# Macaron block: feed-forward pass, 16-head rotary attention, second feed-forward pass

A Trainium2 kernel in raw Bass, and a series of changes to it. Each change is traced through the code, then its result is given.

The kernel runs a layer-normed feed-forward pass with ternary weights and GELU over four 512-token chunks, then 16-head rotary attention in 32 steps (eight head pairs times four query chunks), then a second feed-forward pass. Each engine has its own hand-written queue inside one block. The tensor queue writes the eight PSUM banks, scalar evaluates GELU, squares and exponentials, vector computes statistics, row maxima and updates, gpsimd handles scales and biases, and sync and gpsimd move rows by DMA. Queries and keys are split into three bfloat16 parts, and the row maxima are scattered into extra rows of `QT` that stand against ones rows of `KT`. Banks and SBUF buffers are reused many times, and only counting semaphores order one engine's reads against another's writes.

## The inputs

The reference program's inputs, by name, type and shape:

~~~text
L0_attn_x: float32 [1, 2048, 128]
L0_attn_wq: float32 [128, 128]
L0_attn_bq: float32 [128]
L0_attn_wk: float32 [128, 128]
L0_attn_bk: float32 [128]
L0_attn_wv: float32 [128, 128]
L0_attn_bv: float32 [128]
L0_attn_wo: float32 [128, 128]
L0_attn_bo: float32 [128]
L0_ffn_W_fc: float32 [512, 128]
L0_ffn_ln_w: float32 [512]
L0_ffn_ln_b: float32 [512]
L0_ffn_W_proj: float32 [128, 512]
~~~

## The kernel

This version passes the check below. Parts that the changes do not touch are left out, as marked.

~~~python
from contextlib import ExitStack
import numpy as np
import concourse.bass as bass
from concourse import mybir
F32 = mybir.dt.float32
BF16 = mybir.dt.bfloat16
ALU = mybir.AluOpType
ACT = mybir.ActivationFunctionType
AX = mybir.AxisListType
P = 128
S = 2048
D = 128
H = 512
NH = 16
HD = D // NH
NT = S // P
CT = 4
NC = NT // CT
CS = CT * P
KH = H // P
LN_EPS = 1e-5
ABS_EPS = 1e-6
Q_PART = (0, 1, 0, 1, 2, 0)
K_PART = (0, 1, 1, 0, 0, 2)
HR = 64
R_QK = len(Q_PART) * HD
R_ALL = R_QK + 3
PAIRS = NH // 2
SCALE = float(1.0 / np.sqrt(np.float32(HD)))
VW = 2 * HD
VCOLS = NH * VW + 32 - VW
A_STEP = CT * NC
B_STEP = 2 * NT
QH = CS // 2
PV_LAG = 2
LEAD_FIRST = 34
LEAD = 25
LEAD_STEP = 48
CUTS_FIRST = 11
FILL_FROM = 8
PRING = 16
NG = NC * PAIRS
UNITS = NG * A_STEP
TOP_AT = 1
CUT_AT = 3
REC_AT = 6
OUT_AT = 2
ROW_DMAS = 4
OD_DMAS = 4
TURNS = ((0, 0), (1, 0), (0, 1), (1, 1), (0, 2), (0, 3), (1, 2), (1, 3))
ORDER = [(g, q, kb) for g, kb in TURNS for q in range(CT)]
ORDER += [(g, u % CT, u // CT) for g in range(2, NG) for u in range(A_STEP)]
LAST_OF = [max(n for n, (of, _, _) in enumerate(ORDER) if of == g) for g in range(NG)]
WIDE_FROM = (2 * (UNITS - LEAD) + 3) // 4 * 4
WIDE = 5
WIDE_OUT_AT = 6
LATE = {(NG - 2, 19): ("O", 0), (NG - 2, 23): ("O", 1), (NG - 2, 31): ("O", 2),
        (NG - 1, 11): ("F", 0), (NG - 1, 15): ("F", 1), (NG - 1, 23): ("F", 2), (NG - 1, 27): ("H", 0)}
WARM = 7
W_DMAS = 9
QK_SEQ = ("K0", "Q0", "K1", "K2", "K3")
UNIT_SEQ = (("K0", 0), ("K0", 1), ("Q0", 0), ("Q0", 1), ("K1", 0), ("K1", 1), ("K2", 0), ("Q1", 0),
            ("K2", 1), ("Q1", 1), ("K3", 0), ("K3", 1), ("Q2", 0), ("Q2", 1), ("Q3", 0), ("Q3", 1))
UNIT_BANK = (3, 2, 3, 2, 2, 3, 7, 4, 5, 6, 4, 6, 7, 4, 6, 7)
XT_BANK = (2, 3, 2, 3, 2, 3, 6, 7)
V_BANK = (4, 5, 5, 5)
PLACE_SEQ = (("K0", 0), ("Q0", 0), ("K0", 1), ("Q0", 1), ("K1", 0), ("K1", 1), ("K2", 0), ("K2", 1), ("K3", 0), ("K3", 1))
PLACE_BANK = (4, 6, 4, 6, 4, 6, 4, 6, 4, 6)
PARTS = 3
Q_STEPS = 3
Q_DMAS = len(Q_PART)
C_EXP = 3
C_ONE = 1
C_RING = PRING // 2
# ... lines 75 to 82 left out
def macaron(nc, x, wq, bq, wk, bk, wv, bv, wo, bo, w_fc, ln_w, ln_b, w_proj, out):
    rope_dram = nc.inline_tensor(rope_tables(), name="rope_tables").ap()
    q_dram = nc.dram_tensor("q_bounce", [NC - 1, P, 3, CS], BF16, kind="Internal").ap()
    k_dram = nc.dram_tensor("part_bounce", [len(QK_SEQ), P // 2, 3, CS], BF16, kind="Internal").ap()
    ones_dram = nc.inline_tensor(np.full((3, PAIRS // 2, S // 2), 0x3F803F80, np.uint32).view(np.float32), name="ones_rows").ap()
    recip_dram = nc.dram_tensor("recip_bounce", [NC - 1, P, CS // HD], F32, kind="Internal").ap()
    with ExitStack() as ctx:
        def sb(name, shape, dt=F32):
            return ctx.enter_context(nc.sbuf_tensor(name, shape, dt))
        def sem(name):
            return ctx.enter_context(nc.semaphore(name))
        ps = ctx.enter_context(nc.psum_tensor("ps", [P, 8, 512], F32))
        psb = ps[:, :, :].bitcast(BF16)
        FC, TP = 0, 7
        PR = (4, 6)
        TB, MB, WB = 4, 5, 6
        A0, EXP, PO = 0, (4, 5, 7), 6
        X = sb("X", [P, NT, D])
        X1 = sb("X1", [P, NT, D])
        X2 = sb("X2", [P, NT, D])
        Y = X1
        XB = sb("XB", [P, NT, D])
# ... lines 105 to 108 left out
        XT = ring[:, 2 * KH + 2:2 * KH + 4, :]
# ... lines 110 to 142 left out
        WT = sb("WT", [P, 2, D])
        WQK = sb("WQK", [P, 2, 2, D])
# ... lines 145 to 158 left out
        KT = sb("KT", [P, PAIRS, S], BF16)
        QT = sb("QT", [P, PAIRS, S], BF16)
        XF = QT[:, 0:2, :].rearrange("p j n -> p (j n)").bitcast(F32)
        OT = X[:, :, :].rearrange("p t d -> p (t d)")
        OD = rope[:, :, 0:2 * CS].rearrange("p k (c n) -> p c k n", c=2)
# ... lines 164 to 201 left out
        ln_ve = sem("ln_ve")
        ln_rs = sem("ln_rs")
        xn_ready = sem("xn_ready")
        xt_done = sem("xt_done")
        xt_ready = sem("xt_ready")
        fc_ready = sem("fc_ready")
        h_ready = sem("h_ready")
        s_ready = sem("s_ready")
        sq_ready = sem("sq_ready")
        hid_used = sem("hid_used")
        h_var = sem("h_var")
        h_rs = sem("h_rs")
        pr_ready = sem("pr_ready")
        x1_ready = sem("x1_ready")
        x2_ready = sem("x2_ready")
        xb_ready = sem("xb_ready")
        x2_bias = sem("x2_bias")
        v_set = sem("v_set")
        unit_ready = sem("unit_ready")
# ... lines 221 to 250 left out
        od_rec = sem("od_rec")
        rec_out = sem("rec_out")
        rec_in = sem("rec_in")
        ot_ready = sem("ot_ready")
        turned = sem("turned")
        taken = sem("taken")
        o_ready = sem("o_ready")
        y_ready = sem("y_ready")
        y_out = sem("y_out")
        block = ctx.enter_context(nc.Block())
        def row_slots(h, j, c, a):
            to = QT[HR * h + R_QK:HR * h + R_ALL, j, c * CS:(c + 1) * CS]
            return to.rearrange("r (q a n) -> r q a n", q=CT, a=4)[:, :, a, :]
        def sum_rows(h, kind, half, g):
            j, c = g % PAIRS, g // PAIRS
            r, to = 64 * h + 32 * half + HD * kind, 64 * h + HD * j
            if kind and c < NC - 1:
                n = HD // 2
                return (dense[to + n * half:to + n * (half + 1), c % 2, :],
                        outT[r:r + 1, g % 2, :].rearrange("r (x n) -> r x n", x=n))
            return (OD[to:to + HD, c % 2, kind, half * QH:(half + 1) * QH], outT[r:r + HD, g % 2, :])
        def q_slots(h, c, r):
            at = q_dram[c - 1].rearrange("(j h d) s n -> h d j s n", h=2, d=HD)
            return QT[HR * h + HD * r:HR * h + HD * (r + 1), :, c * CS:(c + 1) * CS], at[h][:, :, Q_PART[r], :]
        def half_slots(h, s, r):
            n, c = "QK".index(QK_SEQ[s][0]), int(QK_SEQ[s][1])
            at = k_dram[s].rearrange("(j h d) s n -> h d j s n", h=2, d=HD)
            return ((QT, KT)[n][HR * h + HD * r:HR * h + HD * (r + 1), PAIRS // 2:PAIRS, c * CS:(c + 1) * CS],
                    at[h][:, :, (Q_PART, K_PART)[n][r], :])
        def unit_bank(x, k):
            return UNIT_BANK[UNIT_SEQ.index((x, k))]
        def unit_emptied(x, k):
            before = UNIT_SEQ[:UNIT_SEQ.index((x, k)) + 1]
            if x in QK_SEQ:
                return unit_turned, sum(y in QK_SEQ for y, _ in before)
            return unit_kept, sum(y not in QK_SEQ for y, _ in before)
        def place_emptied(x, par):
            return place_ev, PLACE_SEQ.index((x, par)) + 1
        def place_bank(x, par):
            return PLACE_BANK[PLACE_SEQ.index((x, par))]
        def fc_bank(n, k):
            return FC + ((n * KH + k) % 2 if n < NC else k)
        def hid_of(n):
            return hid[n % 2 if n < NC else 0]
        def late_tiles(bank):
            return ps[:, bank, :].rearrange("p (t d) -> p t d", t=CT)
        def o_tiles(c):
            return late_tiles(A0 + c % 2 if c < NC - 1 else TP)
        def f_tiles(c):
            return late_tiles((A0 + 1, A0, A0 + 1, FC + 1)[c])
        def exp_bank(n):
            if n < WIDE_FROM:
                return EXP[n % C_EXP]
            i = (n - WIDE_FROM) % WIDE
            return EXP[(WIDE_FROM + i) % C_EXP] if i < C_EXP else A0 + i - 1
        def chunk(t, c):
            return t[:, bass.ds(c * CT, CT), :]
        @block.sync
        def _(sp):
            tokens = x.rearrange("a (t p) d -> p (a t) d", p=P)
            sp.dma_start(wfc_n[:, :, :], w_fc.rearrange("(k p) d -> p k d", p=P)).then_inc(wf_in, 16)
            sp.dma_start(X[:, 0:CT, :], tokens[:, 0:CT, :]).then_inc(x0_in, 16)
            sp.dma_start(wpj_n[:, :], w_proj).then_inc(wp_in, 16)
            sp.dma_start(X[:, CT:NT, :], tokens[:, CT:NT, :]).then_inc(x_in, 16)
            sp.wait_ge(x_in, 16)
            sp.wait_ge(w_in, 16 * W_DMAS)
            for n in range(2):
                sp.dma_start(rope[:, n, :], rope_dram[:, n, :]).then_inc(rope_in, 16)
            for h in range(2):
                sp.dma_start(KT[HR * h + R_QK:HR * h + R_ALL, PAIRS // 2:PAIRS, :].bitcast(F32), ones_dram).then_inc(k_ones_in, 16)
            def rows(g):
                j, c = g % PAIRS, g // PAIRS
                sp.wait_ge(rows_ready, g + 1)
                for a in range(4):
                    sp.dma_start(row_slots(0, j, c, a), mrow[32 * a:32 * a + 3 * CT, g % 2, :])\
                        .then_inc(m_in[0][j], 16)
            def sums(g):
                sp.wait_ge(po_free, g + C_ONE + 1)
                if g >= 2 * PAIRS and g % PAIRS == 0:
                    sp.wait_ge(ot_ready, g // PAIRS - 1)
                for kind in range(2):
                    for half in range(2):
                        to, at = sum_rows(0, kind, half, g)
                        sp.dma_start(to, at).then_inc(o_out[0][g % 2], 16)
            def spread(c):
                sp.wait_ge(od_rec, c + 1)
                sp.dma_start(recip_dram[c], dense[:, c % 2, :]).then_inc(rec_out, 16)
                sp.wait_ge(rec_out, 16 * (c + 1))
                whole = recip_dram[c].rearrange("(g s) n -> g (s n)", s=HD)
                sp.dma_start(OD[:, c % 2, 1, :], whole.unsqueeze(1).broadcast_to([NH, HD, CS])).then_inc(rec_in, 16)
            def q_bounce(c):
                sp.wait_ge(q_step, 7 * c)
                sp.dma_start(q_dram[c - 1], q_cut[:, :, :]).then_inc(q_out, 16)
            def q_scatter(c, first):
                sp.wait_ge(q_out, 16 * c)
                for r in range(first, first + Q_DMAS // 2):
                    to, at = q_slots(0, c, r)
                    sp.dma_start(to, at).then_inc(q_in[0][c - 1], 16)
            def half_bounce(s):
                sp.wait_ge(cut2, s + 1)
                sp.dma_start(k_dram[s], parts[s % PARTS][P // 2:P, :, :]).then_inc(half_out[s], 16)
            def half_scatter(s):
                sp.wait_ge(half_out[s], 16)
                for r in range(Q_DMAS):
                    to, at = half_slots(0, s, r)
                    sp.dma_start(to, at).then_inc(half_in[0][s], 16)
            half_bounce(0)
            half_bounce(1)
# ... lines 359 to 371 left out
                if g > PAIRS and g % PAIRS == 3:
                    spread(g // PAIRS - 1)
                c = g // Q_STEPS
                if 1 <= c < NC:
                    if g % Q_STEPS == 0:
                        q_bounce(c)
                    else:
                        q_scatter(c, Q_DMAS // 2 * (g % Q_STEPS - 1))
            sums(NG - 1)
            for c in range(NC):
                sp.wait_ge(y_ready, c + 1)
                sp.dma_start(out.rearrange("a (t p) d -> p (a t) d", p=P)[:, c * CT:(c + 1) * CT, :],
                             chunk(Y, c)).then_inc(y_out, 16)
            sp.wait_ge(y_out, 16 * NC)
        @block.gpsimd
        def _(pool):
            g = nc.gpsimd
            for free, credit in ((p_ready, C_EXP), (pv_done, C_RING), (po_free, C_ONE)):
                pool.sem_inc(free, credit)
            g.memset(ident[:, :], 0.0)
            g.memset(identb[:, :], 0.0)
            g.memset(place[:, :, :, :, :], 0.0)
            g.memset(mp[:, :, :], 0.0).then_inc(ident0, 1)
            pool.wait_ge(ident0, 1)
            g.affine_select(out=ident[:, :], in_=ident[:, :], compare_op=ALU.not_equal, fill=1.0, base=0,
                            pattern=[[-1, P]], channel_multiplier=1).then_inc(made, 1)
# ... lines 398 to 404 left out
            g.memset(ones[:, :], 1.0).then_inc(consts, 1)
            pool.wait_ge(made, 2)
            g.tensor_tensor(stacked[:, :], identb[:, 0:32], identb[:, 32:64], ALU.add).then_inc(made, 1)
            g.tensor_tensor(k_ones[:, 0:3], ident[:, R_QK:R_ALL], ident[:, HR + R_QK:HR + R_ALL], ALU.add).then_inc(made, 1)
            pool.wait_ge(made, 4)
            g.tensor_tensor(stacked[:, :], stacked[:, :], identb[:, 64:96], ALU.add).then_inc(made, 1)
            g.tensor_tensor(k_ones[:, 3:4], k_ones[:, 0:1], k_ones[:, 1:2], ALU.add).then_inc(made, 1)
            pool.wait_ge(made, 6)
            g.tensor_tensor(stacked[:, :], stacked[:, :], identb[:, 96:128], ALU.add)
            g.tensor_tensor(k_ones[:, 3:4], k_ones[:, 3:4], k_ones[:, 2:3], ALU.add).then_inc(consts, 1)
            pool.wait_ge(consts, 2)
            def ln_scale(which, c, b):
                n = c + NC * which + 1
                pool.wait_ge(ln_mv, n)
                t = slice(b * CT, (b + 1) * CT)
                g.tensor_tensor(ve[:, t], mv[:, t, 1], eps[:, :], ALU.add).then_inc(ln_ve, 1)
                pool.wait_ge(ln_ve, n)
                g.tensor_tensor(rs[:, t], ve[:, t], half_neg[:, :], ALU.pow).then_inc(ln_rs, 1)
            def residual(p, c):
                g.tensor_tensor(chunk(XB, c), chunk((X, X2)[p], c),
                                halfb[:, :].unsqueeze(1).broadcast_to([P, CT, D]), ALU.add).then_inc(xb_ready, 1)
            def hidden_scale(p, c):
                pool.wait_ge(h_var, c + p * NC + 1)
                g.tensor_tensor(rsh[:, :], var4[:, :], half_neg[:, :], ALU.pow).then_inc(h_rs, 1)
            ln_scale(0, 0, 0)
            g.memset(Vx[:, :, 0:NH * VW].rearrange("p t (h n) -> p t h n", n=VW)[:, :, :, HD:VW], 1.0)
            g.memset(Vx[:, :, NH * VW:VCOLS], 1.0).then_inc(v_set, 1)
            for c in range(1, NC):
                ln_scale(0, c, c)
            pool.wait_ge(wbar_ready, 2)
            for c in range(NC):
                residual(0, c)
            hidden_scale(0, 0)
            ln_scale(1, 0, 0)
            hidden_scale(0, 1)
            ln_scale(1, 1, 1)
            hidden_scale(0, 2)
            ln_scale(1, 2, 2)
            hidden_scale(0, 3)
            ln_scale(1, 3, 3)
            def value_bias(c):
                pool.wait_ge(v_free, c + 1)
                to = Vx[:, c * CT:(c + 1) * CT, 0:NH * VW].rearrange("p t (h n) -> p t h n", n=VW)[:, :, :, 0:HD]
                bias = biasB[:, 2, :].rearrange("p (h n) -> p h n", n=HD).unsqueeze(1).broadcast_to([P, CT, NH, HD])
                g.tensor_tensor(to, to, bias, ALU.add).then_inc(v_biased, 1)
            def half_scatter(s):
                pool.wait_ge(half_out[s], 16)
                for r in range(Q_DMAS):
                    to, at = half_slots(1, s, r)
                    g.dma_start(to, at).then_inc(half_in[1][s], 16)
            def bias_rows(c):
                g.tensor_tensor(chunk(X2, c), chunk(X1, c),
                                biasB[:, 3, :].unsqueeze(1).broadcast_to([P, CT, D]), ALU.add).then_inc(x2_bias, 1)
            def q_piece(c, piece):
                cosine, sine = (rope[:, k, c * CS:(c + 1) * CS] for k in range(2))
                a, b = qraw[:, c - 1, 0, :], qraw[:, c - 1, 1, :]
                done = 7 * (c - 1)
                if piece == 0:
                    pool.wait_ge(unit_kept, 2 * c)
                    g.tensor_tensor(a, a, cosine, ALU.mult).then_inc(q_step, 1)
                    g.tensor_tensor(b, b, sine, ALU.mult).then_inc(q_step, 1)
                elif piece == 1:
                    pool.wait_ge(q_step, done + 2)
                    if c > 1:
                        pool.wait_ge(q_out, 16 * (c - 1))
                    g.tensor_tensor(q_cut[:, 0, :], a, b, ALU.add).then_inc(q_step, 1)
                    g.tensor_tensor(a, a, b, ALU.add).then_inc(q_step, 1)
                else:
                    pool.wait_ge(q_step, done + 4)
                    g.tensor_tensor(q_cut[:, 1, :], a, q_cut[:, 0, :], ALU.subtract).then_inc(q_step, 1)
                    g.tensor_tensor(a, a, q_cut[:, 0, :], ALU.subtract).then_inc(q_step, 1)
                    pool.wait_ge(q_step, done + 6)
                    g.tensor_tensor(q_cut[:, 2, :], a, q_cut[:, 1, :], ALU.subtract).then_inc(q_step, 1)
            def q_scatter(c, first):
                pool.wait_ge(q_out, 16 * c)
                for r in range(first, first + Q_DMAS // 2):
                    to, at = q_slots(1, c, r)
                    g.dma_start(to, at).then_inc(q_in[1][c - 1], 16)
            MSTEPS = 4
            def cut_max(i):
                done = [0]
                def step(ins):
                    done[0] += 1
                    ins.then_inc(m_step, 1)
                    pool.wait_ge(m_step, i * MSTEPS + done[0])
                def by_head(t):
                    return t.rearrange("p (h q) -> p h q", h=2)
# ... lines 492 to 503 left out
            def rows(i):
                j, c = i % PAIRS, i // PAIRS
                pool.wait_ge(rows_ready, i + 1)
                for a in range(4):
                    g.dma_start(row_slots(1, j, c, a), mrow[32 * a + 3 * CT:32 * a + 6 * CT, i % 2, :])\
                        .then_inc(m_in[1][j], 16)
            def sums(i):
                pool.wait_ge(po_free, i + C_ONE + 1)
                if i >= 2 * PAIRS and i % PAIRS == 0:
                    pool.wait_ge(ot_ready, i // PAIRS - 1)
                for kind in range(2):
                    for half in range(2):
                        to, at = sum_rows(1, kind, half, i)
                        g.dma_start(to, at).then_inc(o_out[1][i % 2], 16)
            def divide(c):
                pool.wait_ge(rec_in, 16 * (c + 1))
                g.tensor_tensor(OT[:, c * CS:(c + 1) * CS], OD[:, c % 2, 0, :], OD[:, c % 2, 1, :], ALU.mult)\
                    .then_inc(ot_ready, 1)
# ... lines 522 to 565 left out
        def _(dve):
            v = nc.vector
            def rows_of(src, c, i):
                return src[:, bass.ds(c * CT + i, 1), :].rearrange("p t d -> p (t d)")
            def row_stats(src, c, b):
                for i in range(CT):
                    v.bn_stats(st[:, b * CT + i, :], rows_of(src, c, i))
                dve.drain()
                for i in range(CT):
                    last = v.bn_aggr(mv[:, b * CT + i, :], st[:, b * CT + i, :])
                last.then_inc(ln_mv, 1)
            def norm_rows(which, src, c, b):
                n = c + NC * which
                dve.wait_ge(ln_rs, n + 1)
                if 2 <= n < 2 * NC:
                    dve.wait_ge(xt_done, n - 1)
                for i in range(CT):
                    last = v.tensor_scalar(xl[:, c // 2, c % 2, i, :] if which == 2 else xn[:, n % 2, i, :], rows_of(src, c, i),
                                           mv[:, b * CT + i, 0:1], rs[:, b * CT + i:b * CT + i + 1],
                                           ALU.subtract, ALU.mult)
                last.then_inc(xn_ready, 1)
            natural = (wfc_n[:, :, :].rearrange("p k d -> p (k d)"), wpj_n[:, :])
            def abs_rows(n):
                dve.wait_ge((wf_in, wp_in)[n], 16)
                v.tensor_reduce(asum[:, n:n + 1], natural[n], AX.X, ALU.add, apply_absolute_value=True)\
                    .then_inc(abs_sum, 1)
# ... lines 592 to 630 left out
            v.tensor_copy(biasT[:, :, :], ps[:, MB, 3 * P:4 * P].rearrange("p (n k r) -> p n k r", n=2, k=2)[:, :, :, 0])\
                .then_inc(WpC_ready, 1)
            def add_squares(n):
                for k in range(1, KH):
                    dve.wait_ge(s_ready, n * KH + k + 1)
                    if k == 1 and n >= 2:
                        dve.wait_ge(pr_ready, n - 1)
                    if k > 1:
                        dve.drain()
                    last = v.tensor_tensor(sqsum[:, n % 2, :], sqsum[:, n % 2, :] if k > 1 else sq[:, 0, :], sq[:, k, :],
                                           ALU.add)
                last.then_inc(sq_ready, 1)
            def results(c):
                return ps[:, PR[c]:PR[c] + 2, 0:2 * (D + 2)].rearrange("p b (t n) -> p b t n", t=2)
            def by_bank(t):
                return t.rearrange("p (b t) -> p b t", b=2)
            def variance(n):
                o = results(n % 2)
                dve.wait_ge(pr_ready, n + 1)
                v.tensor_scalar(by_bank(mean2[:, :]), o[:, :, :, D], 2.0 / H, None, ALU.mult)
                v.tensor_scalar(by_bank(var4[:, :]), o[:, :, :, D + 1], 4.0 / H, 4.0 * LN_EPS, ALU.mult, ALU.add)
                dve.drain()
                v.tensor_tensor(msq4[:, :], mean2[:, :], mean2[:, :], ALU.mult)
                dve.drain()
                v.tensor_tensor(var4[:, :], var4[:, :], msq4[:, :], ALU.subtract)
                dve.drain()
                v.tensor_scalar(var4[:, :], var4[:, :], 4.0 * LN_EPS, None, ALU.max).then_inc(h_var, 1)
            def update(n):
                o = results(n % 2)
                p, c = n // NC, n % NC
                dst = (X1, Y)[p]
                dve.wait_ge(xb_ready, n + 1)
                dve.wait_ge(h_rs, n + 1)
                for i in range(CT):
                    last = v.scalar_tensor_tensor(rows_of(dst, c, i), o[:, i // 2, i % 2, 0:D],
                                                  rsh[:, i:i + 1], rows_of(XB, c, i), ALU.mult, ALU.add)
                last.then_inc((x1_ready, y_ready)[p], 1)
            def stats1(c):
                dve.wait_ge(x1_ready, c + 1)
                row_stats(X1, c, c)
            def norm1(c):
                norm_rows(1, X1, c, c)
            def turned_half(x, k):
                s, n, c = QK_SEQ.index(x), "QK".index(x[0]), int(x[1])
                dve.wait_ge(unit_ready, UNIT_SEQ.index((x, k)) + 1)
                if s >= 2:
                    dve.wait_ge(cut2, s - 1)
                v.scalar_tensor_tensor(turn[:, s % 2, k, :], ps[:, unit_bank(x, k), :], biasT[:, n, k:k + 1],
                                       rope[:, k, c * CS:(c + 1) * CS], ALU.add, ALU.mult).then_inc(unit_turned, 1)
            def turned_sum(x):
                s = QK_SEQ.index(x)
                dve.wait_ge(unit_turned, 2 * s + 2)
                v.tensor_tensor(turn[:, s % 2, 0, :], turn[:, s % 2, 0, :], turn[:, s % 2, 1, :], ALU.add)\
                    .then_inc(whole, 1)
            def rest(x):
                s = QK_SEQ.index(x)
                dve.wait_ge(cut0, s + 1)
                v.tensor_tensor(turn[:, s % 2, 1, :], turn[:, s % 2, 0, :], parts[s % PARTS][:, 0, :], ALU.subtract)\
                    .then_inc(rest_ready, 1)
            def last_part(x):
                s = QK_SEQ.index(x)
                dve.wait_ge(cut1, s + 1)
                v.tensor_tensor(parts[s % PARTS][:, 2, :], turn[:, s % 2, 1, :], parts[s % PARTS][:, 1, :], ALU.subtract)\
                    .then_inc(cut2, 1)
            norm_rows(0, X, 2, 2)
            row_stats(X, 3, 3)
            add_squares(0)
            norm_rows(0, X, 3, 3)
            variance(0)
            add_squares(1)
            update(0)
            stats1(0)
            variance(1)
            norm1(0)
            update(1)
            stats1(1)
            dve.wait_ge(rope_in, 32)
            dve.wait_ge(xb_ready, NC)
            turned_half("K0", 0)
            turned_half("K0", 1)
            add_squares(2)
            norm1(1)
            turned_sum("K0")
            variance(2)
            turned_half("Q0", 0)
            rest("K0")
            update(2)
            turned_half("Q0", 1)
            stats1(2)
            turned_sum("Q0")
            add_squares(3)
            rest("Q0")
            last_part("K0")
            variance(3)
            turned_half("K1", 0)
            turned_half("K1", 1)
            update(3)
            turned_sum("K1")
            last_part("Q0")
            stats1(3)
# ... lines 731 to 733 left out
            def row_max(n):
                g, q, kb = ORDER[n]
                bank = A0 + 2 * (n % 2)
                dve.wait_ge(a_ready, n + 1)
                v.tensor_reduce(mh[:, g % 2, :, q, kb], ps[:, bank:bank + 2, :], AX.X, ALU.max)\
                    .then_inc(a_free, 1)
            def whole_max(i):
                dve.wait_ge(a_free, LAST_OF[i] + 1)
                if i:
                    dve.wait_ge(mp_ready, i)
                v.tensor_reduce(top[:, :], mh[:, i % 2, :, :, :].rearrange("p h q n -> p (h q) n"), AX.X, ALU.max)\
                    .then_inc(top_ready, 1)
            def max_rows(i):
                dve.wait_ge(mp_ready, i + 1)
                if i >= 2:
                    for h in range(2):
                        dve.wait_ge(m_in[h][(i - 2) % PAIRS], 16 * ROW_DMAS * ((i - 2) // PAIRS + 1))
                v.transpose(mrow[:, i % 2, :], mp[:, i % 2, :]).then_inc(rows_ready, 1)
            def reciprocals(c):
                for h in range(2):
                    for x in range(2):
                        dve.wait_ge(o_out[h][x], 16 * OD_DMAS * (c + 1) * PAIRS // 2)
                sums = dense[:, c % 2, :] if c < NC - 1 else OD[:, c % 2, 1, :]
                v.reciprocal(sums, sums).then_inc(od_rec, 1)
            for n in range(UNITS):
# ... lines 759 to 769 left out
                if n == 8:
                    turned_half("K3", 1)
                if n == 9:
                    turned_sum("K3")
                    last_part("K2")
                if n == 12:
                    rest("K3")
                if n == 15:
                    last_part("K3")
                if n - TOP_AT in LAST_OF:
                    whole_max(LAST_OF.index(n - TOP_AT))
                if n - CUT_AT in LAST_OF:
                    max_rows(LAST_OF.index(n - CUT_AT))
                g, u = n // A_STEP, n % A_STEP
                if g > PAIRS and g % PAIRS == 3 and u == REC_AT:
                    reciprocals(g // PAIRS - 1)
            whole_max(NG - 1)
            max_rows(NG - 1)
            def take(c):
                dve.wait_ge(turned, c + 1)
                v.tensor_copy(XF[:, c * CS:(c + 1) * CS].rearrange("p (t d) -> p t d", t=CT), f_tiles(c)).then_inc(taken, 1)
            def output_chunk(c):
                dve.wait_ge(o_ready, c + 1)
                v.tensor_tensor(chunk(X2, c), o_tiles(c), chunk(X2, c), ALU.add).then_inc(x2_ready, 1)
                dve.wait_ge(x2_ready, c + 1)
                row_stats(X2, c, c)
# ... lines 796 to 824 left out
        def _(act):
# ... lines 826 to 871 left out
            def square(n, k):
                act.wait_ge(h_ready, n * KH + k + 1)
                if n and k == 0:
                    act.wait_ge(sq_ready, n)
                a.activation(sq[:, k, :], hid_of(n)[:, k, :], ACT.Square).then_inc(s_ready, 1)
            def squares(n):
                for k in range(KH):
                    square(n, k)
            def gelus(n):
                for k in range(KH):
                    gelu(n, k)
# ... lines 883 to 902 left out
            def second_cut(x):
                s = QK_SEQ.index(x)
                act.wait_ge(rest_ready, s + 1)
                a.copy(parts[s % PARTS][:, 1, :], turn[:, s % 2, 1, :]).then_inc(cut1, 1)
            def keep(c, k):
                act.wait_ge(unit_ready, UNIT_SEQ.index((f"Q{c}", k)) + 1)
                act.wait_ge(WpC_ready, 2)
                a.activation(qraw[:, c - 1, k, :], ps[:, unit_bank(f"Q{c}", k), :], ACT.Identity, bias=biasT[:, 0, k:k + 1])\
                    .then_inc(unit_kept, 1)
            def put(x, par):
                c, bank = int(x[1]), place_bank(x, par)
                act.wait_ge(placed, PLACE_SEQ.index((x, par)) + 1)
                at = ps[:, bank:bank + 2, :]
                if x[0] == "K":
                    a.activation(KT[:, par:par + 3:2, c * CS:(c + 1) * CS], at, ACT.Identity, bias=k_ones[:, 3:4])\
                        .then_inc(place_ev, 1)
                else:
                    a.copy(QT[:, par:par + 3:2, c * CS:(c + 1) * CS], at).then_inc(place_ev, 1)
            def values(c):
                act.wait_ge(v_ready, c + 1)
                act.wait_ge(v_set, 1)
                a.copy(Vx[:, c * CT:(c + 1) * CT, 0:NH * VW].rearrange("p t (h n) -> p t h n", n=VW)[:, :, :, 0:HD],
                       ps[:, V_BANK[c], :].rearrange("p (t h n) -> p t h n", t=CT, n=HD)).then_inc(v_free, 1)
# ... lines 926 to 980 left out
            values(3)
            first_cut("K3")
            keep(3, 0)
            second_cut("K3")
            put("K2", 0)
            keep(3, 1)
            put("K2", 1)
            put("K3", 0)
            put("K3", 1)
            def exp_tile(g, k):
                n = g * B_STEP + k
                act.wait_ge(b_ready, n + 1)
                if k % 2 == 0:
                    act.wait_ge(pv_done, n // 2 + 1)
                a.activation(ring[:, n % PRING, :], ps[:, exp_bank(n), :], ACT.Exp, scale=SCALE).then_inc(p_ready, 1)
            def take_out(g):
                act.wait_ge(pv_done, (g + 1) * NT + C_RING)
                if g >= 2:
                    for h in range(2):
                        act.wait_ge(o_out[h][g % 2], 16 * OD_DMAS * (g // 2))
                a.copy(outT[:, g % 2, :], ps[:, PO, 0:QH]).then_inc(po_free, 1)
            for g in range(NG):
                for k in range(B_STEP):
                    exp_tile(g, k)
                    if g and k == (OUT_AT if g * B_STEP < WIDE_FROM else WIDE_OUT_AT):
                        take_out(g - 1)
            take_out(NG - 1)
            for n in range(NC, 2 * NC):
                gelus(n)
                squares(n)
        @block.tensor
        def _(pe):
            t = nc.tensor
            def put_xt(n, *emptied):
                pe.wait_ge(xn_ready, n + 1)
                for event, count in emptied:
                    pe.wait_ge(event, count)
                for i in range(CT):
                    last = t.transpose(ps[:, XT_BANK[n], i * P:(i + 1) * P], xn[:, n % 2, i, :], ident[:, :])
                last.then_inc(xt_done, 1)
            def expand_block(n, k):
                c = n % NC
                if n >= NC:
                    pe.wait_ge(h_ready, (n - 1) * KH + k + 1)
                elif n * KH + k >= 2:
                    pe.wait_ge(h_ready, n * KH + k - 1)
                if n < NC and k == 0:
                    pe.wait_ge(xt_ready, n + 1)
                t.matmul(ps[:, fc_bank(n, k), :], WfcT[:, k * P:(k + 1) * P], XF[:, c * CS:(c + 1) * CS],
                         start=True, stop=True).then_inc(fc_ready, 1)
            def expand(n):
                for k in range(KH):
                    expand_block(n, k)
            def warm(n, bank):
                for _ in range(n):
                    t.matmul(ps[:, bank, 0:H], identb[:, :], warm_in[:, :], start=True, stop=True)
            def sum_abs(n):
                pe.wait_ge(abs_sum, n + 1)
                t.matmul(ps[:, MB, n:n + 1], ones[:, :], asum[:, n:n + 1], start=True, stop=True).then_inc(abs_all, 1)
            def turn_ternary(n):
                pe.wait_ge(tern_ready, n + 1)
                for k in range(KH):
                    last = t.transpose(psb[:, TB, n * H + k * P:n * H + (k + 1) * P], tern[:, n, k * P:(k + 1) * P],
                                       identb[:, :])
                last.then_inc(tern_turned, 1)
            def other_weights():
                pe.wait_ge(act_setup, 1)
# ... lines 1048 to 1052 left out
                for n in range(2):
                    for k in range(2):
                        at = 3 * P + 32 * (2 * n + k)
                        last = t.transpose(ps[:, MB, at:at + 32], (biasB, biasR)[k][0:32, n, :], ident[0:32, 0:32])
                last.then_inc(folded, 1)
                for n in range(4):
                    last = t.transpose(ps[:, WB, n * P:(n + 1) * P], w_n[:, n, :] if n < 3 else wo_n[:, :], ident[:, :])
                last.then_inc(w_turned, 1)
            def out_tile(i, parity):
                bank = PR[parity] + i // 2
                return ps[:, bank, i % 2 * (D + 2):(i % 2 + 1) * (D + 2)]
            def contract(n):
                pe.wait_ge(h_ready, (n + 1) * KH)
                if n == 0:
                    pe.wait_ge(WpC_ready, 2)
                if n == 1:
                    pe.wait_ge(w_ready, 1)
                if 2 <= n < NC:
                    pe.wait_ge(x1_ready, n - 1)
                if n >= NC + 2:
                    pe.wait_ge(y_ready, n - NC - 1)
                for i in range(CT):
                    for k in range(KH):
                        last = t.matmul(out_tile(i, n % 2)[:, 0:D + 1], hid_of(n)[:, k, i * P:(i + 1) * P], WpC[:, k, :],
                                        start=(k == 0), stop=(k == KH - 1))
                last.then_inc(hid_used, 1)
            def sum_squares(n):
                pe.wait_ge(sq_ready, n + 1)
                for i in range(CT):
                    last = t.matmul(out_tile(i, n % 2)[:, D + 1:D + 2], sqsum[:, n % 2, i * P:(i + 1) * P],
                                    ones[:, 0:1], start=True, stop=True)
                last.then_inc(pr_ready, 1)
            def unit(x, k, *emptied):
                n, c = "QK".index(x[0]), int(x[1])
                pe.wait_ge(xt_ready, NC + c + 1)
                for event, count in emptied:
                    pe.wait_ge(event, count)
                t.matmul(ps[:, unit_bank(x, k), :], WQK[:, n, k, :], XT[:, c % 2, :], start=True, stop=True)\
                    .then_inc(unit_ready, 1)
            def value_rows(c, *emptied):
                pe.wait_ge(xt_ready, NC + c + 1)
                for event, count in emptied:
                    pe.wait_ge(event, count)
                for i in range(CT):
                    last = t.matmul(ps[:, V_BANK[c], i * D:(i + 1) * D], XT[:, c % 2, i * P:(i + 1) * P], WT[:, 0, :],
                                    start=True, stop=True)
                last.then_inc(v_ready, 1)
            def place_first(x, par, *emptied):
                s, n = QK_SEQ.index(x), "QK".index(x[0])
                pe.wait_ge(cut2, s + 1)
                for event, count in emptied:
                    pe.wait_ge(event, count)
                for p in range(3):
                    for g in range(2):
                        last = t.matmul(ps[:, place_bank(x, par) + g, :], place[32 * g:32 * (g + 1), n, p, par, :],
                                        parts[s % PARTS][32 * g:32 * (g + 1), p, :], start=(p == 0), stop=(p == 2))
                last.then_inc(placed, 1)
            def max_mm(m):
                n, x = m // 2, m % 2
                g, q, kb = ORDER[n]
                j, c = g % PAIRS, g // PAIRS
                h = 1 - x
                rows = slice(HR * h, HR * h + R_QK)
                if x == 0:
                    if n >= 2:
                        pe.wait_ge(a_free, n - 1)
                    elif n == 0:
                        pe.wait_ge(h_ready, NC * KH)
                    else:
                        pe.wait_ge(*unit_emptied("K1", 1))
                    if g < 2 and q == 0:
                        pe.wait_ge(place_ev, max(PLACE_SEQ.index((y, g)) for y in ("Q0", f"K{kb}")) + 1)
                    if g == PAIRS // 2 and q == 0:
                        for y in ("Q0", f"K{kb}") if kb == 0 else (f"K{kb}",):
                            for part in range(2):
                                pe.wait_ge(half_in[part][QK_SEQ.index(y)], 16 * Q_DMAS)
                    if c and j == 0 and q == 0 and kb == 0:
                        for part in range(2):
                            pe.wait_ge(q_in[part][c - 1], 16 * Q_DMAS)
                at = c * CS + q * P
                mm = t.matmul(ps[:, A0 + 2 * (n % 2) + h, :], QT[rows, j, at:at + P],
                              KT[rows, j, kb * CS:(kb + 1) * CS], start=True, stop=True)
                if x:
                    mm.then_inc(a_ready, 1)
# ... lines 1137 to 1168 left out
            def late(kind, c):
                if kind == "O":
# ... lines 1171 to 1175 left out
                    for i in range(CT):
                        at = c * CS + i * P
                        last = t.matmul(o_tiles(c)[:, i, :], OT[:, at:at + P], WT[:, 1, :], start=True, stop=True)
                    last.then_inc(o_ready, 1)
                elif kind == "H":
                    pe.wait_ge(taken, 2)
                    expand_block(NC, 0)
                else:
                    pe.wait_ge(xn_ready, c + 2 * NC + 1)
                    if c == NC - 1:
                        pe.wait_ge(h_ready, (c - 1 + NC) * KH + 2)
                    for i in range(CT):
                        last = t.transpose(f_tiles(c)[:, i, :], xl[:, c // 2, c % 2, i, :], ident[:, :])
                    last.then_inc(turned, 1)
            def maximum(n):
                if FILL_FROM <= n < LEAD_FIRST:
                    if n >= 2:
                        pe.wait_ge(a_free, n - 1)
                    warm(1, A0 + 2 * (n % 2))
                max_mm(2 * n)
                max_mm(2 * n + 1)
            pe.wait_ge(consts, 1)
            sum_abs(0)
            warm(WARM, FC)
            turn_ternary(0)
            sum_abs(1)
            put_xt(0)
            pe.wait_ge(wfc_ready, 1)
# ... lines 1204 to 1233 left out
            unit("Q0", 1, unit_emptied("K0", 1))
            expand_block(3, 3)
            put_xt(5, unit_emptied("Q0", 0))
            contract(3)
            sum_squares(3)
            unit("K1", 0, unit_emptied("Q0", 1))
            unit("K1", 1, (xt_ready, 6))
            value_rows(0, (x1_ready, 3))
            value_rows(1, (x1_ready, 3))
            place_first("K0", 0, (v_free, 2))
            place_first("Q0", 0, (x1_ready, 4))
            maximum(0)
            put_xt(6, place_emptied("Q0", 0))
            place_first("K0", 1, place_emptied("K0", 0))
            maximum(1)
            unit("K2", 0, place_emptied("Q0", 0))
            maximum(2)
            unit("Q1", 0, place_emptied("K0", 1))
            place_first("Q0", 1, (xt_ready, 7), unit_emptied("K2", 0))
            unit("K2", 1, place_emptied("K0", 1))
            maximum(3)
# ... lines 1255 to 1334 left out
_INS = ['L0_attn_x', 'L0_attn_wq', 'L0_attn_bq', 'L0_attn_wk', 'L0_attn_bk', 'L0_attn_wv', 'L0_attn_bv',
        'L0_attn_wo', 'L0_attn_bo', 'L0_ffn_W_fc', 'L0_ffn_ln_w', 'L0_ffn_ln_b', 'L0_ffn_W_proj']
_OUTS = [((1, S, D), 'float32')]
def kernel(**inputs):
# ... lines 1339 to 1344 left out
    for name in _INS:
        a = _np.ascontiguousarray(inputs[name])
        arrays[f"in_{name}_dram"] = a
        args.append(nc.dram_tensor(f"in_{name}_dram", a.shape, _mybir.dt.from_np(a.dtype), kind="ExternalInput").ap())
    for i, (shape, dtype) in enumerate(_OUTS):
        dt = _mybir.dt.from_np(_np.dtype(dtype))
        args.append(nc.dram_tensor(f"out_{i}_dram", shape, dt, kind="ExternalOutput").ap())
# ... lines 1352 to 1355 left out
~~~

## The check

Each version is built for the chip and then run in the instruction-level simulator with its race detector on. The run must end, and the outputs must be finite and agree with the reference within bounds. A version can fail by a data race (a PSUM bank conflict among them), a semaphore race, a deadlock, NaN or inf, wrong values, a read of memory that it has not written, or a refusal by the build. The simulator fills memory that was never written with NaN and refuses most reads of bytes that still belong to an earlier tile.

## Change 1, to the kernel above

~~~diff
--- before.py
+++ after.py
@@ -208,6 +208,7 @@
         h_ready = sem("h_ready")
         s_ready = sem("s_ready")
         sq_ready = sem("sq_ready")
+        sq_step = sem("sq_step")
         hid_used = sem("hid_used")
         h_var = sem("h_var")
         h_rs = sem("h_rs")
@@ -432,9 +433,25 @@
             for c in range(1, NC):
                 ln_scale(0, c, c)
             pool.wait_ge(wbar_ready, 2)
-            for c in range(NC):
-                residual(0, c)
+            residual(0, 0)
+            residual(0, 1)
+            def add_squares(n):
+                pool.wait_ge(s_ready, n * KH + 2)
+                if n >= 2:
+                    pool.wait_ge(pr_ready, n - 1)
+                to = sqsum[:, n % 2, :]
+                g.tensor_tensor(to, sq[:, 0, :], sq[:, 1, :], ALU.add).then_inc(sq_step, 1)
+                pool.wait_ge(s_ready, n * KH + 3)
+                pool.wait_ge(sq_step, 2 * n + 1)
+                g.tensor_tensor(to, to, sq[:, 2, :], ALU.add).then_inc(sq_step, 1)
+                pool.wait_ge(s_ready, n * KH + 4)
+                pool.wait_ge(sq_step, 2 * n + 2)
+                g.tensor_tensor(to, to, sq[:, 3, :], ALU.add).then_inc(sq_ready, 1)
+            add_squares(0)
+            residual(0, 2)
+            residual(0, 3)
             hidden_scale(0, 0)
+            add_squares(1)
             ln_scale(1, 0, 0)
             hidden_scale(0, 1)
             ln_scale(1, 1, 1)
@@ -694,10 +711,8 @@
                     .then_inc(cut2, 1)
             norm_rows(0, X, 2, 2)
             row_stats(X, 3, 3)
-            add_squares(0)
             norm_rows(0, X, 3, 3)
             variance(0)
-            add_squares(1)
             update(0)
             stats1(0)
             variance(1)
@@ -708,7 +723,6 @@
             dve.wait_ge(xb_ready, NC)
             turned_half("K0", 0)
             turned_half("K0", 1)
-            add_squares(2)
             norm1(1)
             turned_sum("K0")
             variance(2)
@@ -718,7 +732,6 @@
             turned_half("Q0", 1)
             stats1(2)
             turned_sum("Q0")
-            add_squares(3)
             rest("Q0")
             last_part("K0")
             variance(3)
~~~

The change moves the first-pass square sums from the vector queue to a new add_squares on gpsimd, stepped by sq_step, and splits the residual calls around it. Two things are to be checked: whether each add into sqsum sees the finished result of the add before it, and whether sq_ready reaches every count that square and sum_squares wait for.

The new `add_squares` makes three adds into `sqsum[:, n % 2, :]`. The first two each raise `sq_step` by 1, and the following add waits for `2 * n + 1` and then `2 * n + 2`: 1 and 2 for n = 0, 3 and 4 for n = 1. The increments sit on the adds themselves and mark their completion, so each add reads a finished sum.

`sq_ready` rises by 1 per `add_squares` call. The vector queue loses its four first-pass calls, while gpsimd gains only `add_squares(0)` and `add_squares(1)`, so the count stops at 2. `sum_squares(2)` waits `pe.wait_ge(sq_ready, n + 1)`, which is 3, and `square(3, 0)` also needs 3.

Without `sum_squares(2)`, `pr_ready` stays at 2. The vector queue stops in `variance(2)`, which needs 3, so `h_var` stays at 2. Gpsimd stops in `hidden_scale(0, 2)`, which needs 3. Every later instruction of both queues lies behind these waits, so nothing can raise `sq_ready` a third time, and the circle is closed.

Verdict: it deadlocks.

Result: the version deadlocked.

~~~text
DeadlockException: Deadlock detected!
simulate(): machine quiescent with 29 timeline(s) still parked — deadlock:
  core 0 I-1560: parked on SemWait { wait: SyncWait { sync_type: semaphore, id: 138, ant_name: Some("pr_ready"), wait_mode: sem_ge_imm, wait_value: Some(3), wait_reg: None }, receive_overhead_ns: 7 }
  core 0 I-1561: parked on DeviceAcquire { device: Engine { engine: DVE, component: WAIT_STAGE }, role: OTHER, parts: DeviceParts { mask: 65535, mode: 0 } }
  core 0 I-1562: parked on DeviceAcquire { device: Engine { engine: DVE, component: WAIT_STAGE }, role: OTHER, parts: DeviceParts { mask: 65535, mode: 0 } }
  core 0 I-3227: parked on SemWait { wait: SyncWait { sync_type: semaphore, id: 130, ant_name: Some("fc_ready"), wait_mode: sem_ge_imm, wait_value: Some(14), wait_reg: None }, receive_overhead_ns: 4 }
[cut]
~~~

## Change 2, to the kernel above

This one passes the check and is taken as given; some later changes start from it.

~~~diff
--- before.py
+++ after.py
@@ -33,11 +33,12 @@
 B_STEP = 2 * NT
 QH = CS // 2
 PV_LAG = 2
-LEAD_FIRST = 34
+LEAD_FIRST = 29
 LEAD = 25
-LEAD_STEP = 48
-CUTS_FIRST = 11
+LEAD_STEP = 64
+CUTS_FIRST = 2
 FILL_FROM = 8
+FILL_MORE = 14
 PRING = 16
 NG = NC * PAIRS
 UNITS = NG * A_STEP
@@ -257,6 +258,7 @@
         o_ready = sem("o_ready")
         y_ready = sem("y_ready")
         y_out = sem("y_out")
+        y_half = sem("y_half")
         block = ctx.enter_context(nc.Block())
         def row_slots(h, j, c, a):
             to = QT[HR * h + R_QK:HR * h + R_ALL, j, c * CS:(c + 1) * CS]
@@ -297,7 +299,7 @@
         def o_tiles(c):
             return late_tiles(A0 + c % 2 if c < NC - 1 else TP)
         def f_tiles(c):
-            return late_tiles((A0 + 1, A0, A0 + 1, FC + 1)[c])
+            return late_tiles((A0 + 1, A0, A0 + 1, PR[0])[c])
         def exp_bank(n):
             if n < WIDE_FROM:
                 return EXP[n % C_EXP]
@@ -321,7 +323,7 @@
             def rows(g):
                 j, c = g % PAIRS, g // PAIRS
                 sp.wait_ge(rows_ready, g + 1)
-                for a in range(4):
+                for a in range(2 if g == 0 else 4):
                     sp.dma_start(row_slots(0, j, c, a), mrow[32 * a:32 * a + 3 * CT, g % 2, :])\
                         .then_inc(m_in[0][j], 16)
             def sums(g):
@@ -378,11 +380,13 @@
                     else:
                         q_scatter(c, Q_DMAS // 2 * (g % Q_STEPS - 1))
             sums(NG - 1)
-            for c in range(NC):
+            y_rows = out.rearrange("a (t p) d -> p (a t) d", p=P)
+            for c in range(NC - 1):
                 sp.wait_ge(y_ready, c + 1)
-                sp.dma_start(out.rearrange("a (t p) d -> p (a t) d", p=P)[:, c * CT:(c + 1) * CT, :],
-                             chunk(Y, c)).then_inc(y_out, 16)
-            sp.wait_ge(y_out, 16 * NC)
+                sp.dma_start(y_rows[:, c * CT:(c + 1) * CT, :], chunk(Y, c)).then_inc(y_out, 16)
+            sp.wait_ge(y_half, 1)
+            sp.dma_start(y_rows[:, NT - CT:NT - CT // 2, :], Y[:, NT - CT:NT - CT // 2, :]).then_inc(y_out, 16)
+            sp.wait_ge(y_out, 16 * (NC + 1))
         @block.gpsimd
         def _(pool):
             g = nc.gpsimd
@@ -664,6 +668,8 @@
                 for i in range(CT):
                     last = v.scalar_tensor_tensor(rows_of(dst, c, i), o[:, i // 2, i % 2, 0:D],
                                                   rsh[:, i:i + 1], rows_of(XB, c, i), ALU.mult, ALU.add)
+                    if n == 2 * NC - 1 and i == CT // 2 - 1:
+                        last.then_inc(y_half, 1)
                 last.then_inc((x1_ready, y_ready)[p], 1)
             def stats1(c):
                 dve.wait_ge(x1_ready, c + 1)
@@ -776,9 +782,13 @@
                     rest("K3")
                 if n == 15:
                     last_part("K3")
-                if n - TOP_AT in LAST_OF:
+                if n == LAST_OF[0]:
+                    whole_max(0)
+                if n == LAST_OF[0] + CUT_AT - TOP_AT:
+                    max_rows(0)
+                if n - TOP_AT in LAST_OF[1:]:
                     whole_max(LAST_OF.index(n - TOP_AT))
-                if n - CUT_AT in LAST_OF:
+                if n - CUT_AT in LAST_OF[1:]:
                     max_rows(LAST_OF.index(n - CUT_AT))
                 g, u = n // A_STEP, n % A_STEP
                 if g > PAIRS and g % PAIRS == 3 and u == REC_AT:
@@ -987,6 +997,9 @@
             put("K2", 1)
             put("K3", 0)
             put("K3", 1)
+            act.wait_ge(rows_ready, 1)
+            for part in range(2, 4):
+                act.dma_start(row_slots(0, 0, 0, part), mrow[32 * part:32 * part + 3 * CT, 0, :]).then_inc(m_in[0][0], 16)
             def exp_tile(g, k):
                 n = g * B_STEP + k
                 act.wait_ge(b_ready, n + 1)
@@ -1008,6 +1021,9 @@
             for n in range(NC, 2 * NC):
                 gelus(n)
                 squares(n)
+            act.wait_ge(y_ready, NC)
+            act.dma_start(out.rearrange("a (t p) d -> p (a t) d", p=P)[:, NT - CT // 2:NT, :], Y[:, NT - CT // 2:NT, :])\
+                .then_inc(y_out, 16)
         @block.tensor
         def _(pe):
             t = nc.tensor
@@ -1071,6 +1087,7 @@
                     pe.wait_ge(x1_ready, n - 1)
                 if n >= NC + 2:
                     pe.wait_ge(y_ready, n - NC - 1)
+                    pe.wait_ge(taken, NC)
                 for i in range(CT):
                     for k in range(KH):
                         last = t.matmul(out_tile(i, n % 2)[:, 0:D + 1], hid_of(n)[:, k, i * P:(i + 1) * P], WpC[:, k, :],
@@ -1183,7 +1200,7 @@
                 else:
                     pe.wait_ge(xn_ready, c + 2 * NC + 1)
                     if c == NC - 1:
-                        pe.wait_ge(h_ready, (c - 1 + NC) * KH + 2)
+                        pe.wait_ge(y_ready, 1)
                     for i in range(CT):
                         last = t.transpose(f_tiles(c)[:, i, :], xl[:, c // 2, c % 2, i, :], ident[:, :])
                     last.then_inc(turned, 1)
~~~

## Change 3, on top of change 2

This one passes the check and is taken as given; a later change starts from it.

~~~diff
--- before.py
+++ after.py
@@ -33,10 +33,10 @@
 B_STEP = 2 * NT
 QH = CS // 2
 PV_LAG = 2
-LEAD_FIRST = 29
+LEAD_FIRST = 31
 LEAD = 25
 LEAD_STEP = 64
-CUTS_FIRST = 2
+CUTS_FIRST = 11
 FILL_FROM = 8
 FILL_MORE = 14
 PRING = 16
@@ -323,7 +323,7 @@
             def rows(g):
                 j, c = g % PAIRS, g // PAIRS
                 sp.wait_ge(rows_ready, g + 1)
-                for a in range(2 if g == 0 else 4):
+                for a in range(4):
                     sp.dma_start(row_slots(0, j, c, a), mrow[32 * a:32 * a + 3 * CT, g % 2, :])\
                         .then_inc(m_in[0][j], 16)
             def sums(g):
@@ -782,13 +782,9 @@
                     rest("K3")
                 if n == 15:
                     last_part("K3")
-                if n == LAST_OF[0]:
-                    whole_max(0)
-                if n == LAST_OF[0] + CUT_AT - TOP_AT:
-                    max_rows(0)
-                if n - TOP_AT in LAST_OF[1:]:
+                if n - TOP_AT in LAST_OF:
                     whole_max(LAST_OF.index(n - TOP_AT))
-                if n - CUT_AT in LAST_OF[1:]:
+                if n - CUT_AT in LAST_OF:
                     max_rows(LAST_OF.index(n - CUT_AT))
                 g, u = n // A_STEP, n % A_STEP
                 if g > PAIRS and g % PAIRS == 3 and u == REC_AT:
@@ -997,9 +993,6 @@
             put("K2", 1)
             put("K3", 0)
             put("K3", 1)
-            act.wait_ge(rows_ready, 1)
-            for part in range(2, 4):
-                act.dma_start(row_slots(0, 0, 0, part), mrow[32 * part:32 * part + 3 * CT, 0, :]).then_inc(m_in[0][0], 16)
             def exp_tile(g, k):
                 n = g * B_STEP + k
                 act.wait_ge(b_ready, n + 1)
~~~

## Change 4, on top of change 2

~~~diff
--- before.py
+++ after.py
@@ -1208,7 +1208,7 @@
                 if FILL_FROM <= n < LEAD_FIRST:
                     if n >= 2:
                         pe.wait_ge(a_free, n - 1)
-                    warm(1, A0 + 2 * (n % 2))
+                    warm(1 if n < FILL_MORE else 2, A0 + 2 * (n % 2))
                 max_mm(2 * n)
                 max_mm(2 * n + 1)
             pe.wait_ge(consts, 1)
@@ -1257,8 +1257,11 @@
             unit("K1", 1, (xt_ready, 6))
             value_rows(0, (x1_ready, 3))
             value_rows(1, (x1_ready, 3))
+            pe.wait_ge(h_ready, NC * KH)
+            warm(3, A0)
             place_first("K0", 0, (v_free, 2))
             place_first("Q0", 0, (x1_ready, 4))
+            warm(5, A0)
             maximum(0)
             put_xt(6, place_emptied("Q0", 0))
             place_first("K0", 1, place_emptied("K0", 0))
~~~

The change adds warm matmuls into bank A0 around the first place_first calls, behind a wait on h_ready, and doubles the filler in maximum from n = FILL_MORE. Two things are to be checked: whether bank A0 holds nothing still to be read whenever warm writes it, and whether h_ready can reach NC * KH before the tensor queue issues the place_first calls behind that wait.

`A0` and `FC` are both bank 0. In the first pass `fc_bank` alternates between banks 0 and 1, and `expand_block` reuses a bank only after `h_ready` counts the block two before. A count of `NC * KH` = 16 means that all 16 blocks have left both banks. `XT_BANK`, `UNIT_BANK`, `V_BANK` and `PLACE_BANK` name neither bank. Both `warm(3, A0)` and `warm(5, A0)` stand behind the wait, and `row_max(0)` reads bank 0 only after `a_ready` 1, raised by `max_mm(1)`, which overwrites all 512 columns with `start=True`.

In `maximum`, bank `A0 + 2 * (n % 2)` was last read by `row_max(n - 2)`, and `pe.wait_ge(a_free, n - 1)` covers that read. Two fillers for n = 14 to 28 write the same bank behind that one wait, and the matmuls of unit n overwrite it.

`expand_block(3, 3)`, the sixteenth block, is issued above the new wait. `contract(3)`, also above it, already waits for `(n + 1) * KH` = 16 of `h_ready`. The new wait is met when the tensor queue arrives there.

Verdict: it passes the check.

Result: the version passed the check.

## Change 5, on top of change 3

~~~diff
--- before.py
+++ after.py
@@ -1201,7 +1201,7 @@
                 if FILL_FROM <= n < LEAD_FIRST:
                     if n >= 2:
                         pe.wait_ge(a_free, n - 1)
-                    warm(1, A0 + 2 * (n % 2))
+                    warm(1 if n < FILL_MORE else 2, A0 + 2 * (n % 2))
                 max_mm(2 * n)
                 max_mm(2 * n + 1)
             pe.wait_ge(consts, 1)
@@ -1250,8 +1250,11 @@
             unit("K1", 1, (xt_ready, 6))
             value_rows(0, (x1_ready, 3))
             value_rows(1, (x1_ready, 3))
+            pe.wait_ge(h_ready, NC * KH)
+            warm(3, A0)
             place_first("K0", 0, (v_free, 2))
             place_first("Q0", 0, (x1_ready, 4))
+            warm(5, A0)
             maximum(0)
             put_xt(6, place_emptied("Q0", 0))
             place_first("K0", 1, place_emptied("K0", 0))
~~~

The change adds three and five warm matmuls into bank A0 around the first place_first calls, with a wait on h_ready, and issues two fillers per maximum from n = FILL_MORE. Two things are to be checked: whether the h_ready wait can be met by work already issued at that point, and whether every bank that warm overwrites has been read by its last consumer.

`expand_block(3, 3)` issues the sixteenth and last first-pass block above the new line. `contract(3)` follows it and waits `pe.wait_ge(h_ready, (n + 1) * KH)`, which for n = 3 is 16. The new wait asks for `NC * KH`, also 16. The tensor queue has therefore passed that count before it arrives there, and nothing behind the wait is needed to meet it.

The eight warm matmuls write `A0`, bank 0. In the first pass `fc_bank` uses banks 0 and 1, and 16 in `h_ready` says that all blocks have been taken from them; the unit, value, transpose and place banks run from 2 to 7. `row_max(0)` reads bank 0 only after `a_ready` 1, and `max_mm(1)`, which raises it, first rewrites all 512 columns with `start=True`.

From n = 14 to 30 two fillers write bank `A0 + 2 * (n % 2)`. Its last consumer is `row_max(n - 2)`, which brings `a_free` to n - 1, and `pe.wait_ge(a_free, n - 1)` precedes both. The tensor engine alone writes the bank until unit n is complete.

Verdict: it passes the check.

Result: the version passed the check.
